# A change to a kernel

A Trainium2 kernel in Tile for eight cores. Each change is traced through the code before it is run; then its result is given, and at the end why.

## The inputs

From the reference program:

~~~python
kernel_name = 'mk_adaln_d1_jaxref_r4_254cea'
~~~

The reference program's inputs, by name, type and shape, before any split over the cores:

~~~text
L0_attn_x: bfloat16 [4, 2048, 256]
L0_attn_qkv_w: bfloat16 [256, 768]
L0_attn_qkv_b: bfloat16 [768]
L0_attn_out_w: bfloat16 [256, 256]
L0_attn_out_b: bfloat16 [256]
L0_ffn_gate_w: bfloat16 [16, 256]
L0_ffn_gate_bias: bfloat16 [16]
L0_ffn_w1: bfloat16 [16, 192, 256]
L0_ffn_w2: bfloat16 [16, 256, 192]
L0_ffn_w3: bfloat16 [16, 192, 256]
L0_ffn_ws1: bfloat16 [192, 256]
L0_ffn_ws2: bfloat16 [256, 192]
L0_ffn_ws3: bfloat16 [192, 256]
L0_c: bfloat16 [4, 256]
L0_wmod: bfloat16 [256, 1536]
~~~

## The kernel

This version passes the check below. Parts that the changes do not touch are left out, as marked.

~~~python
import numpy as np
import ml_dtypes
from concourse import mybir
import concourse.bass as bass
BF = mybir.dt.bfloat16
F16 = mybir.dt.float16
F32 = mybir.dt.float32
I32 = mybir.dt.int32
ACT = mybir.ActivationFunctionType
OP = mybir.AluOpType
AX = mybir.AxisListType
EN = mybir.EngineType
B, T, D = 4, 2048, 256
H, HD = 16, 16
E, I = 16, 192
NCH = 4
MT = 26
KROW = 1024.0
def input_shard_spec():
    ab = ("core_a", "core_b")
    return {"L0_attn_x": (ab, None, None), "L0_c": (ab, None)}
def _tables():
    bf = ml_dtypes.bfloat16
    inv = 1.0 / 10000.0 ** (np.arange(0, HD, 2, dtype=np.float32) / HD)
    fr = np.arange(T, dtype=np.float32)[:, None] * inv[None, :].astype(np.float32)
    rope = np.concatenate([np.sin(fr), np.cos(fr)], -1).astype(np.float32)
    S = rope[:, 0::2].T
    C = rope[:, 1::2].T
    C16 = np.concatenate([C, C], 0)
    S16 = np.concatenate([S, S], 0)
    tab = np.zeros((2, 128, 2, T), np.float32)
    big = 3.0e38
    mask = np.zeros((2, 128, 64), np.float32)
    for par in range(2):
        perm = np.concatenate(
            [np.concatenate([t * 128 + par * 64 + np.arange(64), t * 128 + (1 - par) * 64 + np.arange(64)]) for t in range(16)]
        )
        tab[par, :, 0] = np.tile(C16[:, perm], (8, 1))
        tab[par, :, 1] = np.tile(S16[:, perm], (8, 1))
        p = np.arange(64)
        mask[par, :64] = big * (p[:, None] <= p[None, :])
        mask[par, 64:] = big * par
    p = np.arange(128)
    cols = np.stack(
        [(p // 16) % 2 == 0, (p // 16) % 2 == 1, KROW * (p % 32 == 16), KROW * (p % 32 == 0)], 1
    ).astype(np.float32)
    misc = np.zeros((128, 136), np.float32)
    misc[:, :128] = np.eye(128)
    misc[:, 128:136] = (p[:, None] // 16) == np.arange(8)[None, :]
    return tab.astype(np.float16), mask.astype(bf), cols, misc.astype(bf), np.eye(128, dtype=np.float32)
def kernel(tc, ins, outs):
    nc = tc.nc
    out = outs[0]
    x = ins["L0_attn_x"]
    tab, mask, cols, misc, ident32 = _tables()
    tab_d = nc.inline_tensor(tab, name="ropetab")
    mask_d = nc.inline_tensor(mask, name="masktab")
    cols_d = nc.inline_tensor(cols, name="colstab")
    misc_d = nc.inline_tensor(misc, name="misctab")
    id32_d = nc.inline_tensor(ident32, name="ident32tab")
    idx16 = np.zeros((128, 2, 16), np.int32)
    idx16[:] = 15 - np.arange(16)[None, None, :]
    idx4 = np.zeros((128, 8), np.int32)
    idx4[:] = 3 - (np.arange(8) % 4)[None, :]
    idx_d = nc.inline_tensor(np.concatenate([idx16.reshape(128, 32), idx4], 1), name="idxtab")
    comb_d = [nc.dram_tensor(f"comb_dram{c}", [E, 256], BF) for c in range(NCH)]
    from contextlib import ExitStack
    with ExitStack() as st:
        const = st.enter_context(tc.sbuf_pool(name="const", bufs=1))
        wk = st.enter_context(tc.sbuf_pool(name="wk", bufs=2))
        pp = st.enter_context(tc.sbuf_pool(name="pp", bufs=2))
        rp = st.enter_context(tc.sbuf_pool(name="rp", bufs=8))
        ps_s = st.enter_context(tc.psum_pool(name="ps_s", bufs=1))
        ps_a = st.enter_context(tc.psum_pool(name="ps_a", bufs=1))
        ps_y = st.enter_context(tc.psum_pool(name="ps_y", bufs=1))
        ps_g = st.enter_context(tc.psum_pool(name="ps_g", bufs=1))
        flip = [0]
        def gu(shape, dt, name):
            flip[0] ^= 1
            return ps_g.tile(shape, dt, name=name, tag="AB"[flip[0]])
        def gu_fixed(shape, dt, name, tag):
            return ps_g.tile(shape, dt, name=name, tag=tag)
# ... lines 83 to 85 left out
        def raw(shape, name, dt=BF):
            return rp.tile(shape, dt, name=name, tag="raw")
        prologue = ExitStack()
        prologue.enter_context(tc.manual_schedule(engines={EN.PE, EN.DVE, EN.Pool, EN.Activation, EN.SP}))
        xt = [raw([128, 4, D], f"xt{c}") for c in range(NCH)]
        xv = x[:, :, :].rearrange("b (t two i) d -> (b two) i t d", two=2, i=64)
        c_col = const.tile([128, 2], BF, name="c_col")
        nc.scalar.dma_start(out=c_col[:], in_=ins["L0_c"][0, :].rearrange("(k p) -> p k", p=128))
        wqkv = [raw([128, 768], f"wqkv{k}") for k in range(2)]
        wmod = const.tile([128, 2, 1536], BF, name="wmod")
        wmv = ins["L0_wmod"][:, :].rearrange("(k p) n -> p k n", p=128)
        rtab = const.tile([128, 2, T], F16, name="rtab")
        tv = tab_d[:, :, :, :]
        nc.scalar.dma_start(out=wmod[:, :, 0:512], in_=wmv[:, :, 0:512])
        nc.sync.dma_start(out=xt[0][0:64], in_=xv[bass.ds(par, 1), :, 0:4, :])
        nc.sync.dma_start(out=xt[0][64:128], in_=xv[bass.ds(opar, 1), :, 0:4, :])
        for k in range(2):
            nc.scalar.dma_start(out=wqkv[k][:], in_=ins["L0_attn_qkv_w"][128 * k : 128 * k + 128, :])
        nc.sync.dma_start(out=rtab[:, :, 0:512], in_=tv[bass.ds(par, 1), :, :, 0:512])
        miscs = const.tile([128, 136], BF, name="miscs")
        nc.gpsimd.dma_start(out=miscs[:], in_=misc_d[:, :])
        identb = miscs[:, 0:128]
        brow = const.tile([1, 768], BF, name="brow")
        nc.gpsimd.dma_start(out=brow[:], in_=ins["L0_attn_qkv_b"][:].rearrange("(o n) -> o n", o=1))
        colc = const.tile([128, 4], F32, name="colc")
        nc.gpsimd.dma_start(out=colc[:], in_=cols_d[:, :])
        maskt = const.tile([128, 64], BF, name="maskt")
        xo = const.tile([128, 8, D], BF, name="xo")
        xo_v = x[:, :, :].rearrange("b (cq tt two i) d -> (b two) tt i cq d", two=2, i=64, tt=2)
        wo_raw = const.tile([128, 2, D], BF, name="wo_raw")
        obrow = const.tile([1, D], BF, name="obrow")
        gw_raw = const.tile([16, D], BF, name="gw_raw")
        gb16 = const.tile([128, E], BF, name="gb16")
        id32 = const.tile([128, 128], F32, name="id32")
        idxt = const.tile([128, 40], I32, name="idxt")
        def late_loads():
            for c in range(1, 2):
                nc.sync.dma_start(out=xt[c][0:64], in_=xv[bass.ds(par, 1), :, 4 * c : 4 * c + 4, :])
# ... lines 124 to 139 left out
        KE = const.tile([128, 2, T], F16, name="KE")
        KO = const.tile([128, 2, T], F16, name="KO")
        QE = const.tile([128, 2, 1024], F16, name="QE")
        QO = const.tile([128, 2, 1024], F16, name="QO")
        V = const.tile([128, 16, H, 17], BF, name="V")
        w1T = const.tile([128, 2, MT * 128], BF, name="w1T")
        w3T = const.tile([128, 2, MT * 128], BF, name="w3T")
        w2T = const.tile([128, MT, D], BF, name="w2T")
        ones1 = const.tile([1, 128], BF, name="ones1")
        nc.vector.memset(ones1[:], 1.0)
        warm = const.tile([128, 512], BF, name="warm")
        nc.vector.memset(warm[:], 0.0)
        id16 = const.tile([128, 128], F16, name="id16")
        ones16 = const.tile([1, 128], F16, name="ones16")
        nc.vector.memset(ones16[:], 1.0)
        mhalf = const.tile([128, 16], F32, name="mhalf")
        nc.gpsimd.memset(mhalf[:], -0.5)
        nc.gpsimd.memset(V[:, :, :, 16:17], 1.0)
        wps = ps_y.tile([128, 512], F32, name="wps", tag="y")
        for _ in range(12):
            nc.tensor.matmul(wps[:], lhsT=warm[:, 0:128], rhs=warm[:], start=True, stop=True)
        ctan = const.tile([128, 2], F32, name="ctan")
        nc.scalar.activation(ctan[:], c_col[:], ACT.Tanh, scale=0.5)
        csil = const.tile([128, 2], BF, name="csil")
        chalf = const.tile([128, 2], F32, name="chalf")
# ... lines 165 to 167 left out
        modc = const.tile([128, 12], F32, name="modc")
        opc = const.tile([128, 12], F32, name="opc")
        def mod_cols(j0, j1):
            mps = gu([128, j1 - j0], F32, "mps")
            for j in range(j0, j1):
                for k in range(2):
                    nc.tensor.matmul(mps[:, j - j0 : j - j0 + 1], lhsT=wmod[:, k, 128 * j : 128 * j + 128], rhs=csil[:, k : k + 1], start=(k == 0), stop=(k == 1))
            nc.vector.tensor_copy(out=modc[:, j0:j1], in_=mps[:])
            nc.vector.tensor_scalar(out=opc[:, j0:j1], in0=modc[:, j0:j1], scalar1=1.0, scalar2=None, op0=OP.add)
        mod_cols(0, 4)
        sab = const.tile([128, 2], BF, name="sab")
        nc.vector.tensor_copy(out=sab[:], in_=modc[:, 0:2])
        opn = const.tile([128, 2], F32, name="opn")
        nc.vector.tensor_scalar(out=opn[:], in0=opc[:, 2:4], scalar1=-1.0, scalar2=None, op0=OP.mult)
        Ws = const.tile([128, 2, 4, 256], F16, name="Ws")
        Wv = const.tile([128, 2, 256], F16, name="Wv")
        bcol = const.tile([128, 8], F32, name="bcol")
        bvb = const.tile([128, 2], F16, name="bvb")
        def perm_views(dst, src):
            d = dst.rearrange("p (qk ab) n -> p qk ab n", qk=2)
            sv = src.rearrange("p (h j two) -> p h two j", j=8, two=2)
            da = [d[:, qk, 0, :].rearrange("p (h two j) -> p h two j", two=2, j=8) for qk in range(2)]
            db = [d[:, qk, 1, :].rearrange("p (h two j) -> p h two j", two=2, j=8) for qk in range(2)]
            return sv, da, db
        def scale_w(k):
            sv, da, db = perm_views(Ws[:, k], wqkv[k][:, 0:512])
            sc, scn = opc[:, 2 + k : 3 + k], opn[:, k : k + 1]
            for qk in (1, 0):
                h = slice(16 * qk, 16 * qk + 16)
                if k == 0:
                    nc.vector.tensor_scalar(out=da[qk], in0=sv[:, h], scalar1=sc, scalar2=None, op0=OP.mult)
                    nc.vector.tensor_scalar(out=db[qk][:, :, 0, :], in0=sv[:, h, 1, :], scalar1=scn, scalar2=None, op0=OP.mult)
                    nc.vector.tensor_scalar(out=db[qk][:, :, 1, :], in0=sv[:, h, 0, :], scalar1=sc, scalar2=None, op0=OP.mult)
                else:
                    nc.scalar.mul(da[qk], sv[:, h], sc)
                    nc.scalar.mul(db[qk][:, :, 0, :], sv[:, h, 1, :], scn)
                    nc.scalar.mul(db[qk][:, :, 1, :], sv[:, h, 0, :], sc)
        def bias_rows():
            brs = const.tile([1, 4, 256], F16, name="brs")
            bvr = const.tile([1, 256], F16, name="bvr")
            for n0, n1 in ((0, 512), (512, 768)):
                br = gu([1, n1 - n0], F32, "br")
                for k in range(2):
                    nc.tensor.matmul(br[:], lhsT=sab[:, k : k + 1], rhs=wqkv[k][:, n0:n1], start=(k == 0), stop=False)
                nc.tensor.matmul(br[:], lhsT=ones1[:, 0:1], rhs=brow[:, n0:n1], start=False, stop=True)
                if n0 == 0:
                    sv, da, db = perm_views(brs[:], br[:])
                    for qk in range(2):
                        h = slice(16 * qk, 16 * qk + 16)
                        nc.scalar.copy(da[qk], sv[:, h])
                        nc.scalar.mul(db[qk][:, :, 0, :], sv[:, h, 1, :], -1.0)
                        nc.scalar.copy(db[qk][:, :, 1, :], sv[:, h, 0, :])
                else:
                    nc.scalar.copy(bvr[:], br[:])
            yield
            bps = gu([128, 10], F32, "bps")
            for j in range(10):
                src = brs[:, j // 2, 128 * (j % 2) : 128 * (j % 2) + 128] if j < 8 else bvr[:, 128 * (j - 8) : 128 * (j - 8) + 128]
                nc.tensor.matmul(bps[:, j : j + 1], lhsT=src, rhs=ones16[:, 0:1], start=True, stop=True)
            nc.vector.tensor_copy(out=bcol[:], in_=bps[:, 0:8])
            nc.vector.tensor_copy(out=bvb[:], in_=bps[:, 8:10])
        eps5 = 1e-5
        def proj(c):
# ... lines 231 to 233 left out
            xn = wk.tile([128, 4, D], F16, name="xn")
            mv = wk.tile([128, 4, 2], F32, name="mv")
            ve = wk.tile([128, 4], F32, name="ve")
            rs = wk.tile([128, 4], F32, name="rs")
            for hf in range(2):
                for t in range(2 * hf, 2 * hf + 2):
                    s6 = wk.tile([128, 6], F32, name="s6")
# ... lines 241 to 250 left out
            xnT = wk.tile([128, 2, 4, 128], F16, name="xnT")
# ... lines 252 to 262 left out
            def q_part(g):
# ... lines 264 to 267 left out
                ta = wk.tile([128, 2, 256], F16, name="ta_q")
# ... lines 269 to 272 left out
                qs = wk.tile([128, 256], F16, name="qs")
# ... lines 274 to 279 left out
            def k_part(g):
                ta = wk.tile([128, 2, 512], F16, name="ta_k")
# ... lines 282 to 287 left out
                ks = wk.tile([128, 512], F16, name="ks")
# ... lines 289 to 292 left out
                else:
                    eng.tensor_scalar(out=KO[:, g, cs], in0=ks[:], scalar1=colc[:, 1:2], scalar2=colc[:, 3:4], op0=OP.mult, op1=OP.add)
            def v_part(t2):
                vp = gu([128, 2, 256], F32, "vp")
                for t in range(2):
                    for k in range(2):
                        nc.tensor.matmul(vp[:, t], lhsT=xnT[:, k, 2 * t2 + t, :], rhs=Wv[:, k, :], start=(k == 0), stop=(k == 1))
                t0 = 4 * c + 2 * t2
                nc.vector.tensor_copy(out=V[:, t0 : t0 + 2, :, 0:16], in_=vp[:].rearrange("p t (h d) -> p t h d", h=H))
# ... lines 302 to 316 left out
        gab = const.tile([128, 2, D], F32, name="gab")
        Wo = const.tile([128, 2, D], F16, name="Wo")
        obg = const.tile([1, D], F16, name="obg")
        gwT = const.tile([128, 2, E], F32, name="gwT")
        wo16 = const.tile([128, 2, D], F16, name="wo16")
        csb = const.tile([128, 2, 128], BF, name="csb")
        def wprep_small():
            mod_cols(6, 10)
            nc.vector.tensor_copy(out=csb[:], in_=csil[:].unsqueeze(2).broadcast_to([128, 2, 128]))
            nc.gpsimd.tensor_copy(out=wo16[:], in_=wo_raw[:])
            yield
            gp = gu([128, 2, D], F32, "gp")
            for j, off in ((0, 512), (1, 1280)):
                for k in range(2):
                    nc.tensor.matmul(gp[:, j], lhsT=csb[:, k, :], rhs=wmod[:, k, off : off + 256], start=(k == 0), stop=(k == 1))
            sg = wk.tile([128, 2, D], F32, name="sg", tag="yg")
            ag = wk.tile([128, 2, D], F32, name="ag", tag="yg")
            nc.vector.tensor_scalar(out=sg[:], in0=gp[:], scalar1=0.0, scalar2=2.0, op0=OP.is_ge, op1=OP.mult)
            nc.vector.tensor_scalar(out=sg[:], in0=sg[:], scalar1=-1.0, scalar2=None, op0=OP.add)
            nc.vector.tensor_tensor(out=ag[:], in0=sg[:], in1=gp[:], op=OP.mult)
            nc.vector.scalar_tensor_tensor(out=gab[:], in0=ag[:], scalar=0.25, in1=sg[:], op0=OP.max, op1=OP.mult)
            nc.vector.tensor_tensor(out=Wo[:], in0=wo_raw[:], in1=gab[:, 0:1, :].broadcast_to([128, 2, D]), op=OP.mult)
            yield
            op = gu([1, D], F32, "op")
            for k in range(2):
                nc.tensor.matmul(op[:], lhsT=bvb[:, k : k + 1], rhs=wo16[:, k, :], start=(k == 0), stop=False)
            nc.tensor.matmul(op[:], lhsT=ones1[:, 0:1], rhs=obrow[:], start=False, stop=True)
            nc.vector.tensor_tensor(out=obg[:], in0=op[:], in1=gab[0:1, 0, :], op=OP.mult)
            gt = gu([128, 2, E], BF, "gt")
            for k in range(2):
                nc.tensor.transpose(gt[:, k, :], gw_raw[:, 128 * k : 128 * k + 128], miscs[0:16, 0:16])
            nc.vector.tensor_copy(out=gwT[:], in_=gt[:])
            yield
        groups = [(0, 6), (6, 6), (12, 6), (18, 6), (24, 2)]
        def load_rows(w, ws, m0, n, name):
            r = raw([128, 6, D], name)
            if m0 < 24:
                nc.gpsimd.dma_start(out=r[:], in_=ins[w][:, :, :].flatten_outer_dims()[128 * m0 : 128 * (m0 + n), :].rearrange("(m p) h -> p m h", p=128))
            else:
                nc.gpsimd.memset(r[64:128, 1, :], 0.0)
                nc.gpsimd.dma_start(out=r[:, 0, :], in_=ins[ws][0:128, :])
                nc.gpsimd.dma_start(out=r[0:64, 1, :], in_=ins[ws][128:192, :])
            return r
        def load_cols(m0, n, name):
            r = raw([128, 2, 768], name)
            if m0 < 24:
                e0 = m0 * 128 // I
                for k in range(2):
                    nc.gpsimd.dma_start(
                        out=r[:, k, :].rearrange("p (e i) -> p e i", i=I),
                        in_=ins["L0_ffn_w2"][e0 : e0 + 4, 128 * k : 128 * k + 128, :].rearrange("e p i -> p e i"))
            else:
                nc.gpsimd.memset(r[:, :, I:256], 0.0)
                for k in range(2):
                    nc.gpsimd.dma_start(out=r[:, k, 0:I], in_=ins["L0_ffn_ws2"][128 * k : 128 * k + 128, :])
            return r
        def wprep():
            for m0, n in groups:
                r1 = load_rows("L0_ffn_w1", "L0_ffn_ws1", m0, n, "r1")
                r3 = load_rows("L0_ffn_w3", "L0_ffn_ws3", m0, n, "r3")
                r2 = load_cols(m0, n, "r2")
                for h in range(0, n, 3):
                    hn = min(3, n - h)
                    for dst, r in ((w1T, r1), (w3T, r3)):
                        tp = gu([128, 2, 3, 128], BF, "tp")
                        for i in range(hn):
                            for k in range(2):
                                nc.tensor.transpose(tp[:, k, i, :], r[:, h + i, 128 * k : 128 * k + 128], identb)
                        o = dst[:, :, 128 * (m0 + h) : 128 * (m0 + h + hn)].rearrange("p k (i f) -> p k i f", i=hn)
                        if dst is w1T:
                            nc.vector.tensor_copy(out=o, in_=tp[:, :, 0:hn, :])
                        else:
                            nc.scalar.copy(o, tp[:, :, 0:hn, :])
                        yield
                    tp = gu([128, 3, 2, 128], BF, "tp")
                    for i in range(hn):
                        for k in range(2):
                            nc.tensor.transpose(tp[:, i, k, :], r2[:, k, 128 * (h + i) : 128 * (h + i) + 128], identb)
                    src = tp[:, 0:hn].rearrange("p i k f -> p i (k f)")
                    if m0 < 24:
                        nc.vector.tensor_copy(out=w2T[:, m0 + h : m0 + h + hn, :], in_=src)
                    else:
                        nc.vector.tensor_scalar(out=w2T[:, m0 + h : m0 + h + hn, :], in0=src, scalar1=0.5, scalar2=None, op0=OP.mult)
                    yield
        attn_t = {}
        def attn_units(c):
            units = []
            for g in range(2):
                for par_h, KX, QX in ((0, KE, QE), (1, KO, QO)):
                    hs = [(r, 2 * r + par_h) for r in range(4)]
                    first, last = par_h == 0, par_h == 1
                    for kt in range(0, 4 * c, 2):
                        units.append((g, KX, QX, hs, "full", kt, first and kt == 0, False))
                    units.append((g, KX, QX, hs, "d02", 4 * c, first and c == 0, False))
                    units.append((g, KX, QX, hs, "d13", 4 * c, False, last))
            return units
        def emit_S(c, u):
            g, KX, QX, hs, kind, kt, _, _ = u
            s = ps_s.tile([128, 4, 512], F32, name="st", tag="st")
            q0 = 256 * c
            if kind == "full":
                segs = [(kt, 0, 0, 256), (kt + 1, 256, 0, 256)]
            elif kind == "d02":
                segs = [(kt, 0, 0, 256), (kt + 2, 256, 128, 128)]
            else:
                segs = [(kt + 1, 0, 64, 192), (kt + 3, 192, 192, 64)]
            for k, o, q, n in segs:
                for i, (r, _) in enumerate(hs):
                    nc.tensor.matmul(
                        s[:, i, o : o + n], lhsT=KX[32 * r : 32 * r + 32, g, 128 * k : 128 * k + 128],
                        rhs=QX[32 * r : 32 * r + 32, g, q0 + q : q0 + q + n], start=True, stop=True, skip_group_check=True)
            return s
        def emit_exp(c, u, s):
            kind = u[4]
            p = pp.tile([128, 4, 512], BF, name="pt", tag="pt")
            if kind == "full":
                nc.scalar.activation(p[:], s[:], ACT.Exp, scale=0.25)
                return p
            if kind == "d02":
                nc.scalar.activation(p[:, :, 0:384], s[:, :, 0:384], ACT.Exp, scale=0.25)
                m = p[:, :, 0:384].rearrange("p h (a b) -> p h a b", a=3)[:, :, 0:3:2, 0:64]
            else:
                z = p[:, :, 0:512].rearrange("p h (a b) -> p h a b", a=2)
                nc.gpsimd.memset(z[:, :, :, 0:64], 0.0)
                nc.scalar.activation(p[:, :, 64:256], s[:, :, 0:192], ACT.Exp, scale=0.25)
                nc.scalar.activation(p[:, :, 320:384], s[:, :, 192:256], ACT.Exp, scale=0.25)
                m = z[:, :, :, 64:128]
            nc.vector.tensor_tensor(out=m, in0=m, in1=maskt[:].unsqueeze(1).unsqueeze(1).broadcast_to([128, 4, 2, 64]), op=OP.min)
            return p
        acc_t = {}
        def emit_AV(c, u, p):
            g, KX, QX, hs, kind, kt, first, last = u
            if first:
                acc_t[0] = ps_a.tile([128, 2, 8, 17], F32, name="acc", tag="acc")
            acc = acc_t[0]
            if kind == "full":
                ops = [(kt + j, qb, 256 * j + 128 * qb) for j in range(2) for qb in range(2)]
            elif kind == "d02":
                ops = [(kt, 0, 0), (kt, 1, 128), (kt + 2, 1, 256)]
            else:
                ops = [(kt + 1, 0, 0), (kt + 1, 1, 128), (kt + 3, 1, 256)]
            nops = len(ops) * 4
            n = 0
            for i, (_, hh) in enumerate(hs):
                for t, qb, o in ops:
                    nc.tensor.matmul(
                        acc[:, qb, hh, :], lhsT=p[:, i, o : o + 128], rhs=V[:, t, 8 * g + hh, :],
                        start=(first and n == 0), stop=(last and n == nops - 1), skip_group_check=True)
                    n += 1
            if last:
                if g == 0:
                    attn_t[c] = wk.tile([128, 2, D], F16, name="attn")
                rec = wk.tile([128, 2, 8], F32, name="rec")
                nc.vector.reciprocal(out=rec[:], in_=acc[:, :, :, 16])
                nc.vector.tensor_tensor(
                    out=attn_t[c][:, :, 128 * g : 128 * g + 128].rearrange("p q (h d) -> p q h d", h=8), in0=acc[:, :, :, 0:16],
                    in1=rec[:].unsqueeze(3).broadcast_to([128, 2, 8, 16]), op=OP.mult)
        x1_t, h2T_t, cb_t = {}, {}, {}
        mt = lambda name, shape=[128, 32], dt=F32: wk.tile(shape, dt, name=name)
        def post(c):
            at = attn_t[c]
            aT = wk.tile([128, 2, 2, 128], F16, name="aT")
            tp = gu([128, 2, 2, 128], F16, "tp")
            for k in range(2):
                for qb in range(2):
# ... lines 482 to 489 left out
            x1 = wk.tile([128, 2, D], F32, name="x1", bufs=3)
# ... lines 491 to 497 left out
            ve = mt("ve2", [128, 2])
            nc.vector.tensor_scalar(out=ve[:], in0=mv[:, :, 1], scalar1=eps5, scalar2=None, op0=OP.add)
            rs = mt("rs2", [128, 2])
            nc.gpsimd.tensor_tensor(out=rs[:], in0=ve[:], in1=mhalf[:, 0:2], op=OP.pow)
            yield
            yield
            h2 = wk.tile([128, 2, D], F32, name="h2", bufs=1)
            for qb in range(2):
                nc.vector.tensor_scalar(out=h2[:, qb, :], in0=x1[:, qb, :], scalar1=mv[:, qb, 0:1], scalar2=rs[:, qb : qb + 1], op0=OP.subtract, op1=OP.mult)
            yield
            tf = gu([128, 2, 2, 128], F32, "tf")
            for k in range(2):
                for qb in range(2):
                    nc.tensor.transpose(tf[:, k, qb, :], h2[:, qb, 128 * k : 128 * k + 128], id32[:])
            h2f = wk.tile([128, 2, 256], F32, name="h2f", bufs=1)
            h2T = wk.tile([128, 2, 256], BF, name="h2T", bufs=3)
            h2T_t[c] = h2T
            for k in range(2):
                nc.vector.tensor_scalar(
                    out=h2f[:, k, :], in0=tf[:, k].rearrange("p a b -> p (a b)"), scalar1=opc[:, 8 + k : 9 + k], scalar2=modc[:, 6 + k : 7 + k], op0=OP.mult, op1=OP.add)
            nc.vector.tensor_copy(out=h2T[:], in_=h2f[:])
            yield
            yield
            lg = gu([128, 2, E], F32, "lg")
            for qb in range(2):
                for k in range(2):
                    nc.tensor.matmul(lg[:, qb], lhsT=h2f[:, k, 128 * qb : 128 * qb + 128], rhs=gwT[:, k, :], start=(k == 0), stop=(k == 1))
            th = mt("th", [128, 2, E])
            nc.scalar.activation(th[:], lg[:], ACT.Tanh, scale=0.5)
            yield
            v = nc.vector
# ... lines 529 to 531 left out
            v.tensor_tensor(out=sb[:].rearrange("p (q a) b -> p q (a b)", q=2), in0=sc[:], in1=gb16[:].unsqueeze(1).broadcast_to([128, 2, E]), op=OP.add)
            def keyed(src, n, bits, code, name):
                k1 = mt(name + "k1", [128, n], I32)
                v.tensor_scalar(out=k1[:], in0=src.bitcast(I32), scalar1=31, scalar2=bits, op0=OP.arith_shift_right, op1=OP.bitwise_and)
                v.tensor_tensor(out=k1[:], in0=k1[:], in1=code, op=OP.bitwise_xor)
                k2 = mt(name + "k2", [128, n], I32)
                v.tensor_scalar(out=k2[:], in0=src.bitcast(I32), scalar1=-1 - bits, scalar2=None, op0=OP.bitwise_and)
                k3 = mt(name + "k3", [128, n], I32)
                v.tensor_tensor(out=k3[:], in0=k2[:], in1=k1[:], op=OP.bitwise_or)
                return k3[:].bitcast(F32)
# ... lines 542 to 576 left out
            sl = mt("sl", [128, 2, E])
            v.tensor_tensor(out=sl[:], in0=mmq, in1=m8[:, :, 3:4].broadcast_to([128, 2, E]), op=OP.is_ge)
            v.tensor_tensor(out=sl[:], in0=sl[:], in1=sc[:], op=OP.mult)
            ws = mt("wsum", [128, 2])
            v.tensor_reduce(out=ws[:], in_=sl[:], axis=AX.X, op=OP.add)
            v.tensor_scalar(out=ws[:], in0=ws[:], scalar1=1e-20, scalar2=None, op0=OP.add)
            wr = mt("wr", [128, 2])
            v.reciprocal(out=wr[:], in_=ws[:])
            yield
            cm = wk.tile([128, 2, E], BF, name="cm")
            for qb in range(2):
                v.tensor_scalar(out=cm[:, qb, :], in0=sl[:, qb, :], scalar1=wr[:, qb : qb + 1], scalar2=1.25, op0=OP.mult, op1=OP.mult)
            yield
            yield
            ct = gu([16, 2, 128], BF, "ct")
            for qb in range(2):
                nc.tensor.transpose(ct[:, qb, :], cm[:, qb, :], identb)
            cT = wk.tile([16, 256], BF, name="cT")
            nc.vector.tensor_copy(out=cT[:].rearrange("p (q f) -> p q f", q=2), in_=ct[:])
            nc.sync.dma_start(out=comb_d[c][:, :], in_=cT[:])
            cv = comb_d[c][:, :].rearrange("(j two) (o f) -> two o j f", two=2, o=1)
            cb_t[c] = []
            for j0 in range(0, 8, 2):
                cb = raw([128, 6, 256], "cb")
                cb_t[c].append(cb)
                cbv = cb[:].rearrange("p (j m) f -> p m j f", m=3)
                js = slice(j0, j0 + 2)
                nc.sync.dma_start(out=cbv[:, 0], in_=cv[0][:, js].broadcast_to([128, 2, 256]))
                nc.sync.dma_start(out=cbv[0:64, 1], in_=cv[0][:, js].broadcast_to([64, 2, 256]))
                nc.sync.dma_start(out=cbv[64:128, 1], in_=cv[1][:, js].broadcast_to([64, 2, 256]))
                nc.sync.dma_start(out=cbv[:, 2], in_=cv[1][:, js].broadcast_to([128, 2, 256]))
            yield
        qorder = [12] + list(range(12))
        def moe(c, tail=False):
            h2T = h2T_t[c]
            y = None
            H3 = {}
            NQ = MT // 2
            LAG = 2
            for n in range(NQ + LAG):
                if n >= LAG:
                    m = 2 * qorder[n - LAG]
                    if y is None:
                        y = ps_y.tile([128, 2, D], F32, name="y", tag="y")
                    h3 = H3.pop(n - LAG)
                    for i in range(2):
                        for qb in range(2):
                            nc.tensor.matmul(y[:, qb], lhsT=h3[:, i, 128 * qb : 128 * qb + 128], rhs=w2T[:, m + i, :],
                                             start=(n == LAG and i == 0 and qb == 0), stop=(n == NQ + LAG - 1 and i == 1 and qb == 1), skip_group_check=True)
                if n < NQ:
                    m = 2 * qorder[n]
                    if tail and n % 3:
                        if n == 1:
                            big = ps_s.tile([128, 4, 512], F32, name="gq", tag="st")
                        j = 2 * (n % 3 - 1)
                        A, Bk = big[:, j].rearrange("p (i f) -> p i f", i=2), big[:, j + 1].rearrange("p (i f) -> p i f", i=2)
                    else:
                        A = gu_fixed([128, 2, 256], F32, "ga", "A")
                        Bk = gu_fixed([128, 2, 256], F32, "ub", "B")
                    for b, w in ((A, w1T), (Bk, w3T)):
                        for i in range(2):
                            for k in range(2):
                                nc.tensor.matmul(b[:, i], lhsT=w[:, k, 128 * (m + i) : 128 * (m + i) + 128], rhs=h2T[:, k, :], start=(k == 0), stop=(k == 1))
                    t = wk.tile([128, 2, 256], F32, name="tm", bufs=2)
                    nc.scalar.activation(t[:], A[:], ACT.Tanh, scale=0.5)
                    a = wk.tile([128, 2, 256], BF, name="am", bufs=2)
                    nc.vector.scalar_tensor_tensor(out=a[:], in0=t[:], scalar=1.0, in1=A[:], op0=OP.add, op1=OP.mult)
                    h3 = wk.tile([128, 2, 256], BF, name="hc", bufs=3)
                    if m < 24:
                        hh = wk.tile([128, 2, 256], BF, name="hm", bufs=2)
                        nc.vector.tensor_tensor(out=hh[:], in0=a[:], in1=Bk[:], op=OP.mult)
                        nc.gpsimd.tensor_tensor(out=h3[:], in0=hh[:], in1=cb_t[c][m // 6][:, m % 6 : m % 6 + 2, :], op=OP.mult)
                    else:
                        nc.vector.tensor_tensor(out=h3[:], in0=a[:], in1=Bk[:], op=OP.mult)
                    H3[n] = h3
                yield
            yg = wk.tile([128, 2, D], F32, name="yg")
            nc.vector.tensor_tensor(out=yg[:], in0=y[:], in1=gab[:, 1:2, :].broadcast_to([128, 2, D]), op=OP.mult)
            mine = wk.tile([128, 2, D], BF, name="mine", bufs=2)
            nc.vector.tensor_tensor(out=mine[:], in0=yg[:], in1=x1_t[c][:], op=OP.add)
            every = wk.tile([128, 8, 2, D], BF, name="every", bufs=1)
            with tc.collective(replica_groups=[list(range(8))], shared_outs=[every[:]], sems=1) as cc:
                inc = cc.remote_dma_broadcast_einops(every[:], mine[:], remote_sem=cc.sems[0], repeat="R p q f -> S p R q f")
                cc.wait_inc(cc.sems[0], inc, acquire=[every[:]])
            ov = out[:, :, :].rearrange("b (cq tt two i) d -> two tt i b cq d", two=2, i=64, tt=2)
            ev = every[:].rearrange("p (b two) q d -> p two b q d", two=2)
            for tt in range(2):
                for pr in range(2):
                    eng = nc.sync if not tail or pr == 0 else nc.scalar
                    for q in range(2):
                        eng.dma_start(out=ov[pr, tt, :, :, 2 * c + q, :], in_=ev[64 * tt : 64 * tt + 64, pr, :, q, :])
            yield
        def drain(gens):
            for g in gens:
                for _ in g:
                    pass
        def chain(gens):
            for g in gens:
                yield from g
        class Stream:
            def __init__(self, gens, start, end, steps):
                self.g, self.start, self.end, self.steps, self.done = chain(gens), start, end, steps, 0
            def run(self, i):
                if i < self.start:
                    return
                if self.end >= 10**9:
                    want = self.rate * (i + 1 - self.start)
                else:
                    want = self.steps if i + 1 >= self.end else self.steps * (i + 1 - self.start) / (self.end - self.start)
                while self.done < want:
                    self.done += 1
                    next(self.g, None)
                if i + 1 >= self.end:
                    for _ in self.g:
                        pass
# ... lines 692 to 694 left out
        br = bias_rows()
# ... lines 696 to 707 left out
        base = []
        for c in range(NCH):
            base.append(len(units))
            units += [(c,) + u for u in attn_units(c)]
        n = len(units)
        NP, NM = 10, MT // 2 + 3
        streams = [
            Stream([p0], 0, 3, 5),
            Stream([proj(1), wprep_small()], 1, base[1] - 1, NP + 4),
            Stream([proj(2)], base[1] - 1, base[1] + 12, NP),
            Stream([wprep()], base[1] - 1, base[2] + 4, 25),
            Stream([post(0)], base[1] + 1, base[2] - 1, 12),
            Stream([proj(3)], base[2], base[2] + 16, NP),
            Stream([post(1)], base[2] + 1, base[2] + 14, 12),
            Stream([moe(0)], base[2] + 5, base[3] + 1, NM),
            Stream([post(2)], base[3] + 1, base[3] + 14, 12),
            Stream([chain([moe(1)])], base[3] + 1, base[3] + 17, NM),
        ]
        m2 = moe(2)
        m2s = Stream([m2], base[3] + 17, n, NM - 5)
        m2s.end = 10**9
        m2s.rate = (NM - 5) / (n - base[3] - 17)
        with tc.manual_schedule(engines={mybir.EngineType.PE}):
            S = emit_S(0, units[0][1:])
            for i in range(n):
                c, u = units[i][0], units[i][1:]
                P = emit_exp(c, u, S)
                for st_ in streams + [m2s]:
                    st_.run(i)
                if i + 1 < n:
                    S = emit_S(units[i + 1][0], units[i + 1][1:])
                emit_AV(c, u, P)
            p3 = post(3)
            while True:
                a = next(p3, 1)
                b = next(m2, 1)
                if a == 1 and b == 1:
                    break
            drain([moe(3, True)])
~~~

## The check

Each version is built for the chip and then run in the instruction-level simulator with its race detector on. The run must end, and the outputs must be finite and agree with the reference within bounds. A version can fail by a data race, a semaphore race, a deadlock, NaN or inf, wrong values, a read of memory that it has not written, or a refusal by the build. The simulator fills memory that was never written with NaN and refuses most reads of bytes that still belong to an earlier tile. Tile gives a tile its slot at its first write; tiles of one tag take their slots in the order in which the code first writes them, while other ready work may be reordered; a deadlock over slots is found when the kernel is built.

## Change 1, to the kernel above

~~~diff
--- before.py
+++ after.py
@@ -47,12 +47,18 @@
     misc = np.zeros((128, 136), np.float32)
     misc[:, :128] = np.eye(128)
     misc[:, 128:136] = (p[:, None] // 16) == np.arange(8)[None, :]
-    return tab.astype(np.float16), mask.astype(bf), cols, misc.astype(bf), np.eye(128, dtype=np.float32)
+    sel = np.zeros((16, 24, 128), np.float32)
+    for m in range(24):
+        for half in range(2):
+            e = (128 * m + 64 * half) // I
+            sel[e, m, 64 * half : 64 * half + 64] = 1.0
+    return sel.astype(bf), tab.astype(np.float16), mask.astype(bf), cols, misc.astype(bf), np.eye(128, dtype=np.float32)
 def kernel(tc, ins, outs):
     nc = tc.nc
     out = outs[0]
     x = ins["L0_attn_x"]
-    tab, mask, cols, misc, ident32 = _tables()
+    sel, tab, mask, cols, misc, ident32 = _tables()
+    sel_d = nc.inline_tensor(sel, name="seltab")
     tab_d = nc.inline_tensor(tab, name="ropetab")
     mask_d = nc.inline_tensor(mask, name="masktab")
     cols_d = nc.inline_tensor(cols, name="colstab")
@@ -105,7 +111,7 @@
         miscs = const.tile([128, 136], BF, name="miscs")
         nc.gpsimd.dma_start(out=miscs[:], in_=misc_d[:, :])
         identb = miscs[:, 0:128]
-        brow = const.tile([1, 768], BF, name="brow")
+        brow = raw([1, 768], "brow")
         nc.gpsimd.dma_start(out=brow[:], in_=ins["L0_attn_qkv_b"][:].rearrange("(o n) -> o n", o=1))
         colc = const.tile([128, 4], F32, name="colc")
         nc.gpsimd.dma_start(out=colc[:], in_=cols_d[:, :])
@@ -203,22 +209,22 @@
                     nc.scalar.mul(db[qk][:, :, 0, :], sv[:, h, 1, :], scn)
                     nc.scalar.mul(db[qk][:, :, 1, :], sv[:, h, 0, :], sc)
         def bias_rows():
-            brs = const.tile([1, 4, 256], F16, name="brs")
-            bvr = const.tile([1, 256], F16, name="bvr")
+            br5 = raw([1, 5, 256], "br5", F16)
+            brs, bvr = br5[:, 0:4, :], br5[:, 4, :]
             for n0, n1 in ((0, 512), (512, 768)):
                 br = gu([1, n1 - n0], F32, "br")
                 for k in range(2):
                     nc.tensor.matmul(br[:], lhsT=sab[:, k : k + 1], rhs=wqkv[k][:, n0:n1], start=(k == 0), stop=False)
                 nc.tensor.matmul(br[:], lhsT=ones1[:, 0:1], rhs=brow[:, n0:n1], start=False, stop=True)
                 if n0 == 0:
-                    sv, da, db = perm_views(brs[:], br[:])
+                    sv, da, db = perm_views(brs, br[:])
                     for qk in range(2):
                         h = slice(16 * qk, 16 * qk + 16)
                         nc.scalar.copy(da[qk], sv[:, h])
                         nc.scalar.mul(db[qk][:, :, 0, :], sv[:, h, 1, :], -1.0)
                         nc.scalar.copy(db[qk][:, :, 1, :], sv[:, h, 0, :])
                 else:
-                    nc.scalar.copy(bvr[:], br[:])
+                    nc.scalar.copy(bvr, br[:])
             yield
             bps = gu([128, 10], F32, "bps")
             for j in range(10):
@@ -329,8 +335,8 @@
             for j, off in ((0, 512), (1, 1280)):
                 for k in range(2):
                     nc.tensor.matmul(gp[:, j], lhsT=csb[:, k, :], rhs=wmod[:, k, off : off + 256], start=(k == 0), stop=(k == 1))
-            sg = wk.tile([128, 2, D], F32, name="sg", tag="yg")
-            ag = wk.tile([128, 2, D], F32, name="ag", tag="yg")
+            sg = wk.tile([128, 2, D], F32, name="sg", tag="h2", bufs=1)
+            ag = wk.tile([128, 2, D], F32, name="ag", tag="h2f", bufs=1)
             nc.vector.tensor_scalar(out=sg[:], in0=gp[:], scalar1=0.0, scalar2=2.0, op0=OP.is_ge, op1=OP.mult)
             nc.vector.tensor_scalar(out=sg[:], in0=sg[:], scalar1=-1.0, scalar2=None, op0=OP.add)
             nc.vector.tensor_tensor(out=ag[:], in0=sg[:], in1=gp[:], op=OP.mult)
@@ -371,10 +377,14 @@
                     nc.gpsimd.dma_start(out=r[:, k, 0:I], in_=ins["L0_ffn_ws2"][128 * k : 128 * k + 128, :])
             return r
         def wprep():
-            for m0, n in groups:
-                r1 = load_rows("L0_ffn_w1", "L0_ffn_ws1", m0, n, "r1")
-                r3 = load_rows("L0_ffn_w3", "L0_ffn_ws3", m0, n, "r3")
-                r2 = load_cols(m0, n, "r2")
+            def load(m0, n):
+                return (load_rows("L0_ffn_w1", "L0_ffn_ws1", m0, n, "r1"), load_rows("L0_ffn_w3", "L0_ffn_ws3", m0, n, "r3"), load_cols(m0, n, "r2"))
+            nxt = load(*groups[0])
+            yield
+            for gi, (m0, n) in enumerate(groups):
+                r1, r3, r2 = nxt
+                if gi + 1 < len(groups):
+                    nxt = load(*groups[gi + 1])
                 for h in range(0, n, 3):
                     hn = min(3, n - h)
                     for dst, r in ((w1T, r1), (w3T, r3)):
@@ -394,9 +404,9 @@
                             nc.tensor.transpose(tp[:, i, k, :], r2[:, k, 128 * (h + i) : 128 * (h + i) + 128], identb)
                     src = tp[:, 0:hn].rearrange("p i k f -> p i (k f)")
                     if m0 < 24:
-                        nc.vector.tensor_copy(out=w2T[:, m0 + h : m0 + h + hn, :], in_=src)
+                        nc.vector.tensor_tensor(out=w2T[:, m0 + h : m0 + h + hn, :], in0=src, in1=gab[:, 1:2, :].broadcast_to([128, hn, D]), op=OP.mult)
                     else:
-                        nc.vector.tensor_scalar(out=w2T[:, m0 + h : m0 + h + hn, :], in0=src, scalar1=0.5, scalar2=None, op0=OP.mult)
+                        nc.vector.scalar_tensor_tensor(out=w2T[:, m0 + h : m0 + h + hn, :], in0=src, scalar=0.5, in1=gab[:, 1:2, :].broadcast_to([128, hn, D]), op0=OP.mult, op1=OP.mult)
                     yield
         attn_t = {}
         def attn_units(c):
@@ -441,8 +451,13 @@
                 nc.scalar.activation(p[:, :, 64:256], s[:, :, 0:192], ACT.Exp, scale=0.25)
                 nc.scalar.activation(p[:, :, 320:384], s[:, :, 192:256], ACT.Exp, scale=0.25)
                 m = z[:, :, :, 64:128]
-            nc.vector.tensor_tensor(out=m, in0=m, in1=maskt[:].unsqueeze(1).unsqueeze(1).broadcast_to([128, 4, 2, 64]), op=OP.min)
+            masks.append(m)
             return p
+        masks = []
+        def emit_mask():
+            while masks:
+                m = masks.pop()
+                nc.vector.tensor_tensor(out=m, in0=m, in1=maskt[:].unsqueeze(1).unsqueeze(1).broadcast_to([128, 4, 2, 64]), op=OP.min)
         acc_t = {}
         def emit_AV(c, u, p):
             g, KX, QX, hs, kind, kt, first, last = u
@@ -471,7 +486,7 @@
                 nc.vector.tensor_tensor(
                     out=attn_t[c][:, :, 128 * g : 128 * g + 128].rearrange("p q (h d) -> p q h d", h=8), in0=acc[:, :, :, 0:16],
                     in1=rec[:].unsqueeze(3).broadcast_to([128, 2, 8, 16]), op=OP.mult)
-        x1_t, h2T_t, cb_t = {}, {}, {}
+        x1_t, h2T_t, cb_t, cT_t = {}, {}, {}, {}
         mt = lambda name, shape=[128, 32], dt=F32: wk.tile(shape, dt, name=name)
         def post(c):
             at = attn_t[c]
@@ -500,7 +515,6 @@
             rs = mt("rs2", [128, 2])
             nc.gpsimd.tensor_tensor(out=rs[:], in0=ve[:], in1=mhalf[:, 0:2], op=OP.pow)
             yield
-            yield
             h2 = wk.tile([128, 2, D], F32, name="h2", bufs=1)
             for qb in range(2):
                 nc.vector.tensor_scalar(out=h2[:, qb, :], in0=x1[:, qb, :], scalar1=mv[:, qb, 0:1], scalar2=rs[:, qb : qb + 1], op0=OP.subtract, op1=OP.mult)
@@ -516,7 +530,6 @@
                 nc.vector.tensor_scalar(
                     out=h2f[:, k, :], in0=tf[:, k].rearrange("p a b -> p (a b)"), scalar1=opc[:, 8 + k : 9 + k], scalar2=modc[:, 6 + k : 7 + k], op0=OP.mult, op1=OP.add)
             nc.vector.tensor_copy(out=h2T[:], in_=h2f[:])
-            yield
             yield
             lg = gu([128, 2, E], F32, "lg")
             for qb in range(2):
@@ -582,38 +595,59 @@
             v.tensor_scalar(out=ws[:], in0=ws[:], scalar1=1e-20, scalar2=None, op0=OP.add)
             wr = mt("wr", [128, 2])
             v.reciprocal(out=wr[:], in_=ws[:])
-            yield
             cm = wk.tile([128, 2, E], BF, name="cm")
             for qb in range(2):
                 v.tensor_scalar(out=cm[:, qb, :], in0=sl[:, qb, :], scalar1=wr[:, qb : qb + 1], scalar2=1.25, op0=OP.mult, op1=OP.mult)
-            yield
             yield
             ct = gu([16, 2, 128], BF, "ct")
             for qb in range(2):
                 nc.tensor.transpose(ct[:, qb, :], cm[:, qb, :], identb)
             cT = wk.tile([16, 256], BF, name="cT")
             nc.vector.tensor_copy(out=cT[:].rearrange("p (q f) -> p q f", q=2), in_=ct[:])
-            nc.sync.dma_start(out=comb_d[c][:, :], in_=cT[:])
-            cv = comb_d[c][:, :].rearrange("(j two) (o f) -> two o j f", two=2, o=1)
-            cb_t[c] = []
-            for j0 in range(0, 8, 2):
-                cb = raw([128, 6, 256], "cb")
-                cb_t[c].append(cb)
-                cbv = cb[:].rearrange("p (j m) f -> p m j f", m=3)
-                js = slice(j0, j0 + 2)
-                nc.sync.dma_start(out=cbv[:, 0], in_=cv[0][:, js].broadcast_to([128, 2, 256]))
-                nc.sync.dma_start(out=cbv[0:64, 1], in_=cv[0][:, js].broadcast_to([64, 2, 256]))
-                nc.sync.dma_start(out=cbv[64:128, 1], in_=cv[1][:, js].broadcast_to([64, 2, 256]))
-                nc.sync.dma_start(out=cbv[:, 2], in_=cv[1][:, js].broadcast_to([128, 2, 256]))
+            cT_t[c] = cT
+            if c < NCH - 1:
+                nc.sync.dma_start(out=comb_d[c][:, :], in_=cT[:])
+                cv = comb_d[c][:, :].rearrange("(j two) (o f) -> two o j f", two=2, o=1)
+                cb_t[c] = []
+                for j0 in range(0, 8, 2):
+                    cb = raw([128, 6, 256], "cb")
+                    cb_t[c].append(cb)
+                    cbv = cb[:].rearrange("p (j m) f -> p m j f", m=3)
+                    js = slice(j0, j0 + 2)
+                    nc.sync.dma_start(out=cbv[:, 0], in_=cv[0][:, js].broadcast_to([128, 2, 256]))
+                    nc.sync.dma_start(out=cbv[0:64, 1], in_=cv[0][:, js].broadcast_to([64, 2, 256]))
+                    nc.sync.dma_start(out=cbv[64:128, 1], in_=cv[1][:, js].broadcast_to([64, 2, 256]))
+                    nc.sync.dma_start(out=cbv[:, 2], in_=cv[1][:, js].broadcast_to([128, 2, 256]))
             yield
         qorder = [12] + list(range(12))
         def moe(c, tail=False):
             h2T = h2T_t[c]
             y = None
-            H3 = {}
+            G, HM, H3, CB = {}, {}, {}, {}
             NQ = MT // 2
-            LAG = 2
+            LAG = 4 if tail else 2
+            if tail:
+                big = ps_s.tile([128, 4, 512], F32, name="gq", tag="st")
             for n in range(NQ + LAG):
+                if 1 <= n <= NQ:
+                    A, Bk, t = G.pop(n - 1)
+                    m = 2 * qorder[n - 1]
+                    a = wk.tile([128, 2, 256], BF, name="am", bufs=2)
+                    nc.vector.scalar_tensor_tensor(out=a[:], in0=t[:], scalar=1.0, in1=A, op0=OP.add, op1=OP.mult)
+                    if m < 24:
+                        hh = wk.tile([128, 2, 256], BF, name="hm", bufs=3)
+                        HM[n - 1] = hh
+                    else:
+                        hh = wk.tile([128, 2, 256], BF, name="hc", bufs=3)
+                        H3[n - 1] = hh
+                    nc.vector.tensor_tensor(out=hh[:], in0=a[:], in1=Bk, op=OP.mult)
+                k = n - (2 if tail else 1)
+                if k in HM:
+                    m = 2 * qorder[k]
+                    h3 = wk.tile([128, 2, 256], BF, name="hc", bufs=3)
+                    H3[k] = h3
+                    cbs = CB.pop(k)[:] if tail else cb_t[c][m // 6][:, m % 6 : m % 6 + 2, :]
+                    nc.gpsimd.tensor_tensor(out=h3[:], in0=HM.pop(k)[:], in1=cbs, op=OP.mult)
                 if n >= LAG:
                     m = 2 * qorder[n - LAG]
                     if y is None:
@@ -625,35 +659,30 @@
                                              start=(n == LAG and i == 0 and qb == 0), stop=(n == NQ + LAG - 1 and i == 1 and qb == 1), skip_group_check=True)
                 if n < NQ:
                     m = 2 * qorder[n]
-                    if tail and n % 3:
-                        if n == 1:
-                            big = ps_s.tile([128, 4, 512], F32, name="gq", tag="st")
-                        j = 2 * (n % 3 - 1)
+                    if tail:
+                        j = 2 * (n % 2)
                         A, Bk = big[:, j].rearrange("p (i f) -> p i f", i=2), big[:, j + 1].rearrange("p (i f) -> p i f", i=2)
                     else:
-                        A = gu_fixed([128, 2, 256], F32, "ga", "A")
-                        Bk = gu_fixed([128, 2, 256], F32, "ub", "B")
+                        A = gu_fixed([128, 2, 256], F32, "ga", "A")[:]
+                        Bk = gu_fixed([128, 2, 256], F32, "ub", "B")[:]
                     for b, w in ((A, w1T), (Bk, w3T)):
                         for i in range(2):
                             for k in range(2):
                                 nc.tensor.matmul(b[:, i], lhsT=w[:, k, 128 * (m + i) : 128 * (m + i) + 128], rhs=h2T[:, k, :], start=(k == 0), stop=(k == 1))
                     t = wk.tile([128, 2, 256], F32, name="tm", bufs=2)
-                    nc.scalar.activation(t[:], A[:], ACT.Tanh, scale=0.5)
-                    a = wk.tile([128, 2, 256], BF, name="am", bufs=2)
-                    nc.vector.scalar_tensor_tensor(out=a[:], in0=t[:], scalar=1.0, in1=A[:], op0=OP.add, op1=OP.mult)
-                    h3 = wk.tile([128, 2, 256], BF, name="hc", bufs=3)
-                    if m < 24:
-                        hh = wk.tile([128, 2, 256], BF, name="hm", bufs=2)
-                        nc.vector.tensor_tensor(out=hh[:], in0=a[:], in1=Bk[:], op=OP.mult)
-                        nc.gpsimd.tensor_tensor(out=h3[:], in0=hh[:], in1=cb_t[c][m // 6][:, m % 6 : m % 6 + 2, :], op=OP.mult)
-                    else:
-                        nc.vector.tensor_tensor(out=h3[:], in0=a[:], in1=Bk[:], op=OP.mult)
-                    H3[n] = h3
+                    nc.scalar.activation(t[:], A, ACT.Tanh, scale=0.5)
+                    G[n] = (A, Bk, t)
+                if tail and n >= 2 and n - 1 < NQ:
+                    k = n - 1
+                    m = 2 * qorder[k]
+                    cp = gu([128, 2, 256], F32, "cp")
+                    for i in range(2):
+                        nc.tensor.matmul(cp[:, i], lhsT=selt[(m + i) // 12][:, (m + i) % 12, :], rhs=cT_t[c][:], start=True, stop=True)
+                    CB[k] = wk.tile([128, 2, 256], BF, name="cbt", bufs=2)
+                    nc.scalar.copy(CB[k][:], cp[:])
                 yield
-            yg = wk.tile([128, 2, D], F32, name="yg")
-            nc.vector.tensor_tensor(out=yg[:], in0=y[:], in1=gab[:, 1:2, :].broadcast_to([128, 2, D]), op=OP.mult)
             mine = wk.tile([128, 2, D], BF, name="mine", bufs=2)
-            nc.vector.tensor_tensor(out=mine[:], in0=yg[:], in1=x1_t[c][:], op=OP.add)
+            nc.vector.tensor_tensor(out=mine[:], in0=y[:], in1=x1_t[c][:], op=OP.add)
             every = wk.tile([128, 8, 2, D], BF, name="every", bufs=1)
             with tc.collective(replica_groups=[list(range(8))], shared_outs=[every[:]], sems=1) as cc:
                 inc = cc.remote_dma_broadcast_einops(every[:], mine[:], remote_sem=cc.sems[0], repeat="R p q f -> S p R q f")
@@ -714,33 +743,45 @@
         streams = [
             Stream([p0], 0, 3, 5),
             Stream([proj(1), wprep_small()], 1, base[1] - 1, NP + 4),
-            Stream([proj(2)], base[1] - 1, base[1] + 12, NP),
-            Stream([wprep()], base[1] - 1, base[2] + 4, 25),
-            Stream([post(0)], base[1] + 1, base[2] - 1, 12),
-            Stream([proj(3)], base[2], base[2] + 16, NP),
-            Stream([post(1)], base[2] + 1, base[2] + 14, 12),
+            Stream([proj(2)], base[1] - 1, base[1] + 14, NP),
+            Stream([wprep()], base[1] - 3, base[2] + 4, 26),
+            Stream([post(0)], base[1] + 2, base[2] - 2, 9),
+            Stream([proj(3)], base[2], base[2] + 18, NP),
+            Stream([post(1)], base[2] + 2, base[2] + 16, 9),
             Stream([moe(0)], base[2] + 5, base[3] + 1, NM),
-            Stream([post(2)], base[3] + 1, base[3] + 14, 12),
-            Stream([chain([moe(1)])], base[3] + 1, base[3] + 17, NM),
+            Stream([post(2)], base[3] + 2, base[3] + 16, 9),
+            Stream([moe(1)], base[3] + 1, base[3] + 17, NM),
         ]
         m2 = moe(2)
         m2s = Stream([m2], base[3] + 17, n, NM - 5)
         m2s.end = 10**9
         m2s.rate = (NM - 5) / (n - base[3] - 17)
-        with tc.manual_schedule(engines={mybir.EngineType.PE}):
+        with tc.manual_schedule(engines={EN.PE, EN.DVE, EN.Activation}):
             S = emit_S(0, units[0][1:])
             for i in range(n):
                 c, u = units[i][0], units[i][1:]
                 P = emit_exp(c, u, S)
                 for st_ in streams + [m2s]:
                     st_.run(i)
+                emit_mask()
                 if i + 1 < n:
                     S = emit_S(units[i + 1][0], units[i + 1][1:])
                 emit_AV(c, u, P)
+            selt = [raw([16, 12, 128], f"sel{k}") for k in range(2)]
+            for k in range(2):
+                nc.sync.dma_start(out=selt[k][:], in_=sel_d[:, 12 * k : 12 * k + 12, :])
             p3 = post(3)
-            while True:
-                a = next(p3, 1)
-                b = next(m2, 1)
-                if a == 1 and b == 1:
-                    break
-            drain([moe(3, True)])
+            for _ in range(4):
+                next(p3)
+                next(m2, None)
+            m3 = moe(3, True)
+            next(p3)
+            next(m2, None)
+            next(m3)
+            next(p3)
+            drain([m2])
+            next(p3)
+            next(m3)
+            next(p3)
+            drain([p3])
+            drain([m3])
~~~

### Trace

**Step 1. The hunks.**
- `_tables` adds `sel` [16,24,128], inlined as `sel_d`.
- `brow` moves to tag "raw" (8 slots). `brs` and `bvr` become slices of `br5`, also "raw".
- `sg` and `ag` move from tag "yg" to "h2" and "h2f", each bufs=1.
- `wprep` prefetches one group ahead and gets one more yield. `w2T` is now multiplied by `gab[:, 1:2, :]`.
- The mask op moves from `emit_exp` to `emit_mask`, after the streams.
- `post` loses yields. `cT_t` is kept, and chunk 3 skips the `cb` loads.
- `moe` is repipelined. The DVE work of trip n-1 now sits in trip n. The tail uses four `big` banks, `selt` matmuls and "cbt".
- Stream windows change. The main `manual_schedule` gains DVE and Activation. The ending is rewritten.

**Step 2. Do the "raw" slots hold?** Early tiles are xt0..3, wqkv0..1, brow and br5: 8 for 8 slots. The largest raw tile is 6·256·2 = 3072 bytes. br5 takes 2560 and selt 12·128·2 = 3072, so both fit. Units per chunk are 4·(2c+2) = 8, 16, 24, 32, so base = [0, 8, 24, 48] and n = 80. Groups 0 and 1 plus xt2 and xt3 make 8. Group 0's slots would be enough for group 2, and group 0's transposes need nothing from group 2. `cb` of chunk 0 plus `cb` of chunk 1 also make 8, once xt3 and the weight groups are read. No printed line makes an earlier reader depend on a later raw tile.

**Step 3. Is `gab` written before `w2T` reads it?** `wprep` runs from i=5 at 26/23 = 1.13 steps per unit: 2 steps by i=5, 3 by i=6, 4 by i=7. Step 1 only loads; steps 2 and 3 fill w1T and w3T; step 4 does w2T. The stream with `wprep_small` has end 7, so it drains at i=6 (`if i + 1 >= self.end`) and is listed earlier. `gab` therefore comes first. `sg` and `ag` have their last read there, and `h2` of post(0) comes at i≥10. In the 0.5 case `scalar_tensor_tensor` takes `src` as its one PSUM input, with `gab` in SBUF, which satisfies the one-PSUM-input rule of the Trainium skill's PSUM page.

**Step 4. Do the selector matmuls give the old values?** For m=0 both halves give e=0. For m=1 the starts 128 and 192 give 0 and 1. For m=2, 256 and 320 give 1 and 1. That matches the three `cbv` columns. K is 16 on both operands. `cp` is 2·256·4 = 2048 bytes, one bank. The second start=True clears bits, not data, as the PSUM page says, so the first half stays. `selt` is loaded before `m3` starts.

**Step 5. Do the tail indices close?** With LAG = 4, H3[0] is made at n=1 and read at n=4. HM[1] and CB[1] are made at n=2, H3[1] at n=3, and it is read at n=5. The last, k=12: HM and CB at n=13, H3 at n=14, read at n=16, the final trip. "hc" holds H3[0..2] at n=4; H3[3] at n=5 takes the slot that the y matmul of n=4 released. Trips and keys agree.

**Step 6. What does a non-tail trip of `moe` leave open at its yield?** Trip n writes `A = gu_fixed([128, 2, 256], F32, "ga", "A")[:]` and the matching "B" tile on PE, runs Tanh, and stores `G[n] = (A, Bk, t)`. The DVE readers, `scalar_tensor_tensor(... in1=A ...)` and `tensor_tensor(... in1=Bk ...)`, are emitted in trip n+1. `ps_g` has bufs=1, so both slots of `gu` stay occupied across the yield. Before the change those reads preceded the yield.

**Step 7. Can another stream ask for "A" or "B" in between, and does that hurt?** moe(0) runs from i=29 at 16/20 = 0.8 steps per unit. At i=35 the target is 5.6, so 6 steps are done and trip n=5 is open. post(1) runs from i=26 at 9/14 = 0.643 steps per unit. Each unit runs post(1) before moe(0) by list order. post's last yielding step is:

`ct = gu([16, 2, 128], BF, "ct")`, two transposes, then `nc.vector.tensor_copy(out=cT[:]..., in_=ct[:])`.

Some yields of `post` lie in left-out lines, so the exact unit is not known. If this is step 8 or 9, it falls at i=36 or i=38. moe(0) does not finish its 13 writing trips before i=45, so on either date one trip is open.

Whichever tag `flip` picks, `ct` can take its slot only when the open `ga` or `ub` tile is released, after its DVE read in the following moe trip.

**Step 8. May DVE do that read first?** The loop now opens with `tc.manual_schedule(engines={EN.PE, EN.DVE, EN.Activation})`, which fixes DVE to code order as PE already was. In code order the copy into `cT` precedes the next `am` op. The ring is:
- The DVE copy to `cT` waits for the PE transposes into `ct`.
- Those wait for the slot of tag A or B.
- The slot waits for DVE's `am` or `hm` op of trip n=5 or later.
- That op stands behind the `cT` copy on DVE.

bufs=1 leaves no spare slot, and the tiles of one tag may not swap their first writes. With PE alone listed, DVE could have taken the ready `am` op early; the added engine removes that way out.

**Step 9. Is it a single unlucky spot?** `v_part` of proj(3) has the same shape: `vp = gu(...)` is evacuated by `nc.vector.tensor_copy`, and its window 24 to 42 overlaps moe(0). The ending also steps `p3` and `m2` alternately with m2's trips open, so `p3`'s `ct` or `tf` can meet it again.

**Step 10. The remaining places.** The late mask reads `p` before `emit_AV`, and `masks` is emptied each unit; order holds. SBUF falls: "yg" and the const rows leave about 8 KiB, while "hm" and "cbt" add 3 KiB. Folding `gab` into bf16 `w2T` changes only rounding. The hidden lines of `post` and `proj` do not alter the ring in step 8.

**Step 11. Forecast.** Values, indices and raw slots check out on the printed lines. The slot ring between `moe`'s open A/B tiles and a `gu` user evacuated by DVE holds on every schedule that keeps DVE in code order, so the build should stop with a deadlock over slots before any simulation.

Verdict before the run: it deadlocks (chance of passing: 8 in 100).

### Result

The version deadlocked.

~~~text
concourse.bass_interp.DeadlockException: Deadlock detected!
Tile tf_1890 (needed by I-1891, InstMatmult from kernel.py::525) is waiting for a slot of tag 'B' of pool 'ps_g' (bufs=1); all of that tag's slots are held by ub_1855.
If the tiles on a line above must be live at the same time, raise bufs= for their tag or give some of them another tag.
Core 0, ins I-1892, InstMatmult from kernel.py::525 deadlocked waiting for instruction I-1891, InstMatmult from kernel.py::525 to start in instruction I-1892
Core 0, ins I-1893, InstMatmult from kernel.py::525 deadlocked waiting for instruction I-1892, InstMatmult from kernel.py::525 to start in instruction I-1893
Core 0, ins I-1897, InstTensorScalarPtr from kernel.py::530 deadlocked waiting for instruction I-1892, InstMatmult from kernel.py::525 to complete in instruction I-1897
Core 0, ins I-1897, InstTensorScalarPtr from kernel.py::530 deadlocked waiting for instruction I-1893, InstMatmult from kernel.py::525 to complete in instruction I-1897
Core 0, ins I-1897, InstTensorScalarPtr from kernel.py::530 deadlocked waiting for instruction 
~~~

## Trying a fix

Steps 6 to 8 found this ring, and step 9 named `tf`. Here `tf_1890` waits at I-1891 for tag 'B', held by `ub_1855`; I-1897 waits for the transposes I-1892 and I-1893. The message is cut there. Every `gu` request must emit the deferred A/B reads first.

~~~diff
--- before.py
+++ after.py
@@ -82,8 +82,14 @@
         ps_g = st.enter_context(tc.psum_pool(name="ps_g", bufs=1))
         flip = [0]
+        pend = []
+        def settle():
+            while pend:
+                pend.pop(0)()
         def gu(shape, dt, name):
+            settle()
             flip[0] ^= 1
             return ps_g.tile(shape, dt, name=name, tag="AB"[flip[0]])
         def gu_fixed(shape, dt, name, tag):
+            settle()
             return ps_g.tile(shape, dt, name=name, tag=tag)
         pid = nc.sync.partition_id()
@@ -629,17 +635,19 @@
             if tail:
                 big = ps_s.tile([128, 4, 512], F32, name="gq", tag="st")
+            def combine(j):
+                if j not in G:
+                    return
+                A, Bk, t = G.pop(j)
+                a = wk.tile([128, 2, 256], BF, name="am", bufs=2)
+                nc.vector.scalar_tensor_tensor(out=a[:], in0=t[:], scalar=1.0, in1=A, op0=OP.add, op1=OP.mult)
+                if 2 * qorder[j] < 24:
+                    hh = wk.tile([128, 2, 256], BF, name="hm", bufs=3)
+                    HM[j] = hh
+                else:
+                    hh = wk.tile([128, 2, 256], BF, name="hc", bufs=3)
+                    H3[j] = hh
+                nc.vector.tensor_tensor(out=hh[:], in0=a[:], in1=Bk, op=OP.mult)
             for n in range(NQ + LAG):
-                if 1 <= n <= NQ:
-                    A, Bk, t = G.pop(n - 1)
-                    m = 2 * qorder[n - 1]
-                    a = wk.tile([128, 2, 256], BF, name="am", bufs=2)
-                    nc.vector.scalar_tensor_tensor(out=a[:], in0=t[:], scalar=1.0, in1=A, op0=OP.add, op1=OP.mult)
-                    if m < 24:
-                        hh = wk.tile([128, 2, 256], BF, name="hm", bufs=3)
-                        HM[n - 1] = hh
-                    else:
-                        hh = wk.tile([128, 2, 256], BF, name="hc", bufs=3)
-                        H3[n - 1] = hh
-                    nc.vector.tensor_tensor(out=hh[:], in0=a[:], in1=Bk, op=OP.mult)
+                combine(n - 1)
                 k = n - (2 if tail else 1)
                 if k in HM:
@@ -673,4 +681,6 @@
                     nc.scalar.activation(t[:], A, ACT.Tanh, scale=0.5)
                     G[n] = (A, Bk, t)
+                    if not tail:
+                        pend.append(lambda j=n: combine(j))
                 if tail and n >= 2 and n - 1 < NQ:
                     k = n - 1
~~~

Each `gu` or `gu_fixed` call now emits the pending `am` and `hm` reads before its own first write, so the slot's release precedes the wait in code order on PE, DVE and Activation. Trip n still finds `HM[n - 1]`, and buffer counts are unchanged. The tail keeps its reads in `big`. Left-out lines may hold a tile across a yield, or a fault the ring hid may show; neither is likely. Chance of passing: 83 in 100.

The patched version passed the check.

The run confirms that putting the deferred A/B reads ahead of each `ps_g` request cures the ring; the patched version was not run on a chip. "Every `gu` request must" is too strong: reads before the yield, as in the original kernel, would also free the slots. The patch gives up the deferral only where another `gu` request comes before the next trip. The forecast's "neither is likely" was a guess at left-out lines.

## Why change 1 failed

The rule comes from the code, by bufs=1 and DVE in code order, and the message bears it out: where a slot's last reader stands in code behind an operation that waits for that slot's next tile, on an engine kept in code order, neither can run. The original kernel had both reads before the yield, and its main loop left DVE free.

On a chip. The build stops while the instructions are being ordered, so no program exists and nothing reaches a chip.

The trace in hindsight. The forecast was right. Steps 6 to 8 decided it: the A/B tiles open across the yield, then the DVE ring.

Step 7 is false in "does not finish its 13 writing trips before i=45". At 0.8 steps per unit from i=29, i=44 gives 12.8, so the 13th step runs at i=44; the argument stands.

Step 7 followed `ct` at a guessed "step 8 or 9", since some yields of `post` are left out. The build reported `tf` instead, in the same kind of ring; step 9 mentions `tf`, but only that of `p3`. Likely the reported pair was `post(1)` beside `moe(0)`, which the output does not say.

Of the further meetings in step 9, `vp` of `proj(3)` is possible but was not reported. Step 9 is false in that `p3`'s `ct` can meet an open trip of `m2`. In the failing version `m2` has run 11 steps when the unit loop ends, and its 14th step, which emits the last A/B reads, precedes the fourth step of `p3`, so only the first three steps of `p3` meet an open trip. By the printed yields `ct` stands in the sixth step of `p3` or later; `tf` could meet an open trip only if it stands in the third, which the left-out lines hide. The patched version covers all these meetings, because `gu` itself calls `settle()`.

To carry over. When the last read of a tile whose tag has no spare slot stands past a generator's yield, and the reading engine is kept in code order, list every other generator that can request that tag before the read, and check whether its own reader would stand ahead on that engine.
